# A change to a kernel

A Trainium2 kernel in raw Bass. Each change is traced through the code before it is run; then its result is given, and at the end why.

## The inputs

From the reference program:

~~~python
kernel_name = 'mk_adaln_d1_jaxref_r8_e23f24'
_drawn_inputs = setup_inputs
def setup_inputs(seed: int=0):
    np.random.seed(seed)
    _w = jnp.asarray
    def _L0_attn_setup():
        import jax, jax.numpy as jnp
        import numpy as np
        HIDDEN = 128
        B, S = (8, 256)
        key = jax.random.key(seed)
        k_in, k_w, k_b = jax.random.split(key, 3)
        inputs = jax.random.normal(k_in, (B, S, HIDDEN), dtype=jnp.float32)
        Wq = jax.random.normal(k_w, (HIDDEN, HIDDEN), dtype=jnp.float32) / np.sqrt(HIDDEN)
        bq = jax.random.normal(k_b, (HIDDEN,), dtype=jnp.float32) * 0.01
        return {'inputs': inputs, 'Wq': Wq, 'bq': bq}
    _L0_attn_in = _L0_attn_setup()
    def _L0_ffn_setup():
        import jax, jax.numpy as jnp
        import numpy as np
        B, S, H, FFN, E = (2, 256, 128, 512, 8)
        key = jax.random.key(seed)
        k0, k1, k2, k3 = jax.random.split(key, 4)
        return {'hidden_states': jax.random.normal(k0, (B, S, H), dtype=jnp.float32), 'Wr': jax.random.normal(k1, (H, E), dtype=jnp.float32) * 0.02, 'br': jnp.zeros((E,), dtype=jnp.float32), 'W1': jax.random.normal(k2, (E, H, FFN), dtype=jnp.float32) * 0.02, 'W2': jax.random.normal(k3, (E, FFN, H), dtype=jnp.float32) * 0.02}
    _L0_ffn_in = _L0_ffn_setup()
    _L0_c = _w((lambda *s: np.random.randn(*s).astype(np.float32) * 0.05)(16, 128))
    _L0_wmod = _w((lambda *s: np.random.randn(*s).astype(np.float32) * 0.05)(128, 6 * 128) * 128 ** (-0.5))
    _d = {'L0_attn_inputs': _L0_attn_in['inputs'], 'L0_attn_Wq': _L0_attn_in['Wq'], 'L0_attn_bq': _L0_attn_in['bq'], 'L0_ffn_Wr': _L0_ffn_in['Wr'], 'L0_ffn_br': _L0_ffn_in['br'], 'L0_ffn_W1': _L0_ffn_in['W1'], 'L0_ffn_W2': _L0_ffn_in['W2'], 'L0_c': _L0_c, 'L0_wmod': _L0_wmod}
    _x0 = _d['L0_attn_inputs']
    _d['L0_attn_inputs'] = jax.random.normal(jax.random.fold_in(jax.random.key(seed), 1), (16, 512, 128), dtype=_x0.dtype)
    del _x0
    return _d
def setup_inputs(seed=0):
    import zlib
    import numpy as np
    out = dict(_drawn_inputs(seed))
    spreads = {'L0_ffn_br': (0.0, 0.8)}
    factors = {'L0_attn_bq': 8.0, 'L0_ffn_Wr': 8.0, 'L0_ffn_W1': 7.475, 'L0_ffn_W2': 7.415}
    for name, (base, spread) in spreads.items():
        noise = np.random.default_rng([zlib.crc32(name.encode()), seed]).standard_normal(out[name].shape)
        drawn = base * np.exp(spread * noise) if base else spread * noise
        out[name] = jnp.asarray(drawn.astype(out[name].dtype))
    for name, factor in factors.items():
        out[name] = (out[name] * factor).astype(out[name].dtype)
    return out
~~~

## The kernel

This version passes the check below. Parts that the changes do not touch are left out, as marked.

~~~python
from collections import namedtuple
from contextlib import ExitStack
import concourse.bass as bass
from concourse import mybir
P = 128
F32 = mybir.dt.float32
F32R = mybir.dt.float32r
BF16 = mybir.dt.bfloat16
I32 = mybir.dt.int32
ALU = mybir.AluOpType
ACT = mybir.ActivationFunctionType
AX_X = mybir.AxisListType.X
EPS = 1e-5
PAYLOADS = 5
X_TILES = 6
Batch = namedtuple("Batch", "n p h q r x xr")
def batch_at(n):
    return Batch(n, n % 2, n // 2, n % PAYLOADS, n // PAYLOADS, n % X_TILES, n // X_TILES)
def adaln_block(nc, x_in, Wq, bq, Wr, br, W1, W2, c_in, wmod, out):
    B, S, H = x_in.shape
    E, _, F = W1.shape
    J = S // P
    KF = F // P
    N = B * S
    ROOT = float(H) ** -0.25
    ROW = 3 * H + 4
    ROW_X1, ROW_GATE, ROW_ID, ROW_PROB = H, 2 * H, 3 * H, 3 * H + 1
    TOK = 2 * P
    REGION = N + TOK
    FULL, HALVES = N // TOK, E - 1
    TILES = FULL + HALVES
    RING = 6
    EARLY = 2 * RING
    EARLY_AFTER = B - 6
    assert (EARLY_AFTER * S - E * (TOK - 1) + TOK - 1) // TOK >= EARLY
    REST = FULL - EARLY
    SEGS = 3 * E
    NO_TAIL = (N - E * (TOK - 1) + TOK - 1) // TOK
    assert EARLY + E <= NO_TAIL <= FULL
    assert H == P and J == 4 and F == 512
    rows_dram = nc.dram_tensor("sorted_rows", [E * REGION + TOK, ROW], F32).ap()
    gates_dram = nc.dram_tensor("stored_gates", [B, 2 * H], F32).ap()
    x_view = x_in.rearrange("b (p j) h -> b p (j h)", j=J)
    out_rows = out.rearrange("b s h -> (b s) h")
    with ExitStack() as ctx:
        def sb(name, shape, dt=F32):
            return ctx.enter_context(nc.sbuf_tensor(name, shape, dt))
        def sem(name):
            return ctx.enter_context(nc.semaphore(name))
        scores = [ctx.enter_context(nc.psum_tensor(f"scores{n}", [P, 512], F32)) for n in range(2)]
        flipped = [ctx.enter_context(nc.psum_tensor(f"flipped{n}", [P, 512], F32)) for n in range(2)]
        mixed = [ctx.enter_context(nc.psum_tensor(f"mixed{n}", [P, 512], F32)) for n in range(2)]
        side = [ctx.enter_context(nc.psum_tensor(f"side{n}", [P, 512], F32)) for n in range(2)]
        ident = sb("ident", [P, P])
        upper = sb("upper", [P, P], BF16)
        ones = sb("ones", [P, P], BF16)
        neg_half = sb("neg_half", [P, J])
        region_i = sb("region_i", [P, E + 1], I32)
        region = sb("region", [P, E + 1])
        order_i = sb("order_i", [P, E], I32)
        order = sb("order", [P, E])
        token_id = sb("token_id", [P, B * J], I32)
        tile_i = sb("tile_i", [1, TILES], I32)
        tile_no = sb("tile_no", [1, TILES])
        pad_rows = sb("pad_rows", [P, ROW])
        wq_sb = sb("wq_sb", [P, H])
        bq_sb = sb("bq_sb", [P, 1])
        bq_root = sb("bq_root", [P, 1])
        wr_sb = sb("wr_sb", [P, E])
        br_sb = sb("br_sb", [P, E])
        w1_parts = sb("w1_parts", [P, E, 2, F], F32R)
        up_slot = sb("up_slot", [P, 2, 2, F], F32R)
        down_slot = sb("down_slot", [P, 3, KF, H])
        w2_sb = sb("w2_sb", [P, E * F])
        cond = sb("cond", [B, H])
        cond_e = sb("cond_e", [B, H])
        cond_d = sb("cond_d", [B, H])
        cond_s = sb("cond_s", [B, H])
# ... lines 79 to 113 left out
        h2_t = sb("h2_t", [P, J * P])
        payload = sb("payload", [P, PAYLOADS, J, ROW])
        logit = sb("logit", [P, J * E])
# ... lines 117 to 224 left out
        den_ready = sem("den_ready")
        x1_ready = sem("x1_ready")
        ln2_stats = sem("ln2_stats")
        ln2_moments = sem("ln2_moments")
        var2_ready = sem("var2_ready")
        rstd2_ready = sem("rstd2_ready")
        xn2_ready = sem("xn2_ready")
        xn2_flipped = sem("xn2_flipped")
        h2t_ready = sem("h2t_ready")
        logits_ready = sem("logits_ready")
        logit_ready = sem("logit_ready")
        logit_e_ready = sem("logit_e_ready")
        route_link = sem("route_link")
        probability_ready = sem("probability_ready")
        mask_ready = sem("mask_ready")
        places_ready = sem("places_ready")
        place_link = sem("place_link")
        slots_ready = sem("slots_ready")
        seen_ready = sem("seen_ready")
        ids_ready = sem("ids_ready")
        h2_flipped = sem("h2_flipped")
        h2_ready = sem("h2_ready")
        scattered = [sem(f"scattered{n}") for n in range(PAYLOADS)]
        counts_ready = sem("counts_ready")
        early_counted = sem("early_counted")
        early_link = sem("early_link")
        early_ready = sem("early_ready")
        plan_link = sem("plan_link")
        plan_ready = sem("plan_ready")
        half_plan_ready = sem("half_plan_ready")
# ... lines 255 to 265 left out
        gated_ready = sem("gated_ready")
# ... lines 267 to 269 left out
        def wait(eng, s, value):
            if value > 0:
                eng.wait_ge(s, value)
        def real(b):
            return 0 <= b.n < B
        def attention_slots(slot):
            for k in range(-2, B):
                slot(k)
        def ffn_slots(slot, first):
            for k in range(first, TILES + 1):
                slot(k)
        def real_tile(t):
            return 0 <= t < TILES
        HALF_TILES = range(TILES - 2 * HALVES + 1, TILES, 2)
        def parts(t):
            return 1 if t in HALF_TILES else 2
        def halves_till(t):
            return sum(n < t for n in HALF_TILES)
        def scattered_till(t):
            return sum(16 * parts(n) for n in range(t % RING, t, RING))
        W1_SPLITS = {k: range(k * E // 2, (k + 1) * E // 2) for k in range(2)}
        block = ctx.enter_context(nc.Block())
        @block.sync
        def _(sp):
            def row(b):
                return slice(b.n, b.n + 1)
            def load_x(b):
                if not real(b):
                    return
                wait(sp, x1_ready, J * (b.n - X_TILES + 1))
                sp.dma_start(x_tile[:, b.x:b.x + 1, :, :].rearrange("p b j h -> p b (j h)"),
                             x_view[row(b)].rearrange("b p f -> p b f")
                             ).then_inc(x_loaded[b.x], 16)
            def load_gate1(b):
                if not real(b):
                    return
                wait(sp, v_ready, b.n - 1)
                sp.dma_start(gate1[:, b.p:b.p + 1, :], gates_dram[row(b), 0:H].unsqueeze(0).to_broadcast([P, 1, H])
                             ).then_inc(gate1_loaded[b.p], 16)
            def load_gate2(b):
                if not real(b):
                    return
                wait(sp, scattered[b.q], 16 * J * b.r)
                sp.dma_start(payload[:, b.q, :, ROW_GATE:ROW_GATE + H],
                             gates_dram[row(b), H:2 * H].unsqueeze(1).to_broadcast([P, J, H])
                             ).then_inc(gate2_loaded[b.q], 16)
# ... lines 316 to 322 left out
            def slot(k):
                load_x(batch_at(k + 4))
                load_gate2(batch_at(k))
                load_gate1(batch_at(k + 2))
                if k == -1:
                    sp.dma_start(w1_parts[:, :, 1, :].bitcast(F32), W1.rearrange("e h f -> h e f")
                                 ).then_inc(w1_loaded, 16)
                if k == B - 6:
                    sp.dma_start(w2_sb[:].rearrange("p (e k h) -> p e k h", e=E, k=KF),
                                 W2.rearrange("e (k p) h -> p e k h", p=P)).then_inc(w2_loaded, 16)
            def tile_at(first):
                return rows_dram[bass.ds(first, TOK), :].rearrange("(u p) r -> p u r", p=P)
            def load_early(t):
                wait(sp, y_ready, t - RING + 1)
                first = sp.value_load(early_row[0:1, t:t + 1], min_val=0, max_val=E * REGION)
                sp.dma_start(rows[:, t % RING, :, :], tile_at(first)).then_inc(rows_loaded[t % RING], 16)
            def load(t):
                wait(sp, y_ready, t - RING + 1)
                if parts(t) == 1:
                    n = halves_till(t)
                    first = sp.value_load(half_row[0:1, n:n + 1], min_val=0, max_val=E * REGION)
                    sp.dma_start(rows[:, t % RING, 0, :], rows_dram[bass.ds(first, P), :]
                                 ).then_inc(rows_loaded[t % RING], 16)
                else:
                    n = t - EARLY - halves_till(t)
                    first = sp.value_load(tile_row[0:1, n:n + 1], min_val=0, max_val=E * REGION)
                    sp.dma_start(rows[:, t % RING, :, :], tile_at(first)).then_inc(rows_loaded[t % RING], 16)
            def pad(e):
                first = sp.value_load(tail_row[0:1, e:e + 1], min_val=0, max_val=(E - 1) * REGION + N)
                sp.dma_start(tile_at(first), pad_rows[:].unsqueeze(1).to_broadcast([P, 2, ROW])
                             ).then_inc(tails_filled, 16)
# ... lines 354 to 356 left out
            sp.dma_start(rows_dram[E * REGION:, :].rearrange("(u p) r -> p u r", p=P),
                         pad_rows[:].unsqueeze(1).to_broadcast([P, 2, ROW])).then_inc(tails_filled, 16)
            for k in range(B - 2, B):
                slot(k)
            for n in range(PAYLOADS):
                sp.wait_ge(scattered[n], 16 * J * ((EARLY_AFTER - n + PAYLOADS - 1) // PAYLOADS))
            sp.wait_ge(early_ready, 1)
            for t in range(RING):
# ... lines 365 to 384 left out
        def _(pe):
            pe.wait_ge(s_silu, 1)
            pe.wait_ge(s_consts, 1)
            nc.tensor.transpose(side[0][:, 0:B], silu[:], ident[0:B, 0:B]).then_inc(s_silu_tp, 1)
            pe.wait_ge(s_silu_t, 1)
            pe.wait_ge(s_small2, 16)
            for n, part in enumerate((0, 1, 3, 4)):
                last = nc.tensor.matmul(side[1][:, n * B:(n + 1) * B], wmod_sb[:, part * H:(part + 1) * H],
                                        silu_t[:], start=True, stop=True)
            last.then_inc(s_cols, 1)
            for n, part in enumerate((2, 5)):
                last = nc.tensor.matmul(mixed[1][0:B, n * H:(n + 1) * H], silu_t[:],
                                        wmod_sb[:, part * H:(part + 1) * H], start=True, stop=True)
            last.then_inc(s_rowsp, 1)
            def flip_xn(b):
                if not real(b):
                    return
                pe.wait_ge(xn_ready, b.n + 1)
                if b.n == 0:
                    pe.wait_ge(s_dve0, 6)
                wait(pe, v_ready, b.n)
                for j in range(J):
                    last = nc.tensor.transpose(side[1][:, j * P:(j + 1) * P], xn[:, j, :], ident[:])
                last.then_inc(xn_flipped, 1)
            def project(b):
                if not real(b):
                    return
                pe.wait_ge(h_ready, b.n + 1)
                if b.n == 0:
                    pe.wait_ge(s_small, 64)
                nc.tensor.matmul(side[1][:], wq_sb[:], h_t[:], start=True, stop=True).then_inc(q_projected, 1)
            def flip_v(b):
                if not real(b):
                    return
                pe.wait_ge(q_ready, b.n + 1)
                pe.wait_ge(q_hi_ready, b.n + 1)
                for j in range(J):
                    last = nc.tensor.transpose(side[1][:, j * P:(j + 1) * P],
                                               q_t[:, b.p, j * P:(j + 1) * P], ident[:])
                last.then_inc(v_flipped, 1)
            def score(b, j):
                if not real(b):
                    return
                if j == 0:
                    pe.wait_ge(q_split, b.n + 1)
                wait(pe, exp_done, J * b.n + j - 1)
                mine = slice(j * P, (j + 1) * P)
                o = scores[j % 2][:]
                nc.tensor.matmul(o, q_lo[:, b.p, mine], q_hi[:, b.p, :], start=True, stop=False)
                nc.tensor.matmul(o, q_hi[:, b.p, mine], q_lo[:, b.p, :], start=False, stop=False)
                nc.tensor.matmul(o, q_hi[:, b.p, mine], q_hi[:, b.p, :], start=False, stop=True
                                 ).then_inc(scores_ready, 1)
            def flip_probs(b, j):
                if not real(b):
                    return
                pe.wait_ge(exp_done, J * b.n + j + 1)
                wait(pe, probs_t_ready, J * b.n + j - 1)
                for k in range(J):
                    last = nc.tensor.transpose(flipped[j % 2][:, k * P:(k + 1) * P],
                                               probs[:, j % 2, k * P:(k + 1) * P], ident[:])
                last.then_inc(probs_flipped, 1)
            def mix(b, j):
                if not real(b):
                    return
                pe.wait_ge(probs_t_ready, J * b.n + j + 1)
                if j == 0:
                    pe.wait_ge(v_ready, b.n + 1)
                wait(pe, x1_ready, J * b.n + j - 1)
                for k in range(J):
                    last = nc.tensor.matmul(mixed[j % 2][:, 0:H], probs_t[:, j % 2, k * P:(k + 1) * P],
                                            v_sb[:, b.p, k, :], start=(k == 0), stop=(k == J - 1))
                last.then_inc(attn_done, 1)
            def flip_xn2(b):
                if not real(b):
                    return
                pe.wait_ge(xn2_ready, b.n + 1)
                if b.n > 0:
                    pe.wait_ge(place_link, 3 * (b.n - 1) + 1)
                for j in range(J):
                    last = nc.tensor.transpose(side[0][:, j * P:(j + 1) * P], xn2[:, j, :], ident[:])
                last.then_inc(xn2_flipped, 1)
            def router(b):
                if not real(b):
                    return
                pe.wait_ge(h2t_ready, b.n + 1)
                for j in range(J):
                    last = nc.tensor.matmul(side[0][:, j * E:(j + 1) * E], h2_t[:, j * P:(j + 1) * P],
                                            wr_sb[:], start=True, stop=True)
                last.then_inc(logits_ready, 1)
            def flip_h2(b):
                if not real(b):
                    return
                pe.wait_ge(logit_ready, b.n + 1)
                for j in range(J):
                    last = nc.tensor.transpose(side[0][:, j * P:(j + 1) * P], h2_t[:, j * P:(j + 1) * P],
                                               ident[:])
                last.then_inc(h2_flipped, 1)
            def places(b):
                if not real(b):
                    return
                pe.wait_ge(mask_ready, b.n + 1)
                pe.wait_ge(seen_ready, b.n + 1)
                pe.wait_ge(h2_ready, b.n + 1)
                if b.n == EARLY_AFTER:
                    nc.tensor.matmul(side[0][:, J * E:J * E + E], ones[:], seen[:], start=True, stop=True)
                o = side[0][:, 0:J * E].rearrange("p (j e) -> p j e", e=E)
                nc.tensor.matmul(o, upper[:], mask[:], start=True, stop=False)
                nc.tensor.matmul(o, ones[:], seen[:].unsqueeze(1).to_broadcast([P, J, E]),
                                 start=False, stop=False)
                for d in range(1, J):
                    last = nc.tensor.matmul(o[:, d:J, :], ones[:], mask[:, 0:J - d, :],
                                            start=False, stop=(d == J - 1))
                last.then_inc(places_ready, 1)
            def flip_rows(t):
                if not real_tile(t):
                    return
                pe.wait_ge(rows_loaded[t % RING], 16 * (t // RING + 1))
                if t == 0:
                    pe.wait_ge(v_ready, B)
                wait(pe, f_split, t)
                for u in range(parts(t)):
                    last = nc.tensor.transpose(side[1][:, u * P:(u + 1) * P], rows[:, t % RING, u, 0:H], ident[:])
                last.then_inc(f_flipped, 1)
            def up(t):
                if not real_tile(t):
                    return
                pe.wait_ge(f_split, t + 1)
                pe.wait_ge(up_filled, t + 1)
                if t == 0:
                    pe.wait_ge(exp_done, B * J)
                if t == 1:
                    pe.wait_ge(probs_t_ready, B * J)
                wait(pe, gelu_done, 2 * (t - 1))
                width = P * parts(t)
                chunks = 512 // width
                for f in range(KF):
                    bank = (scores, flipped)[t % 2][f // chunks]
                    o = bank[:, (f % chunks) * width:(f % chunks + 1) * width]
                    hi = up_slot[:, t % 2, 0, f * P:(f + 1) * P]
                    lo = up_slot[:, t % 2, 1, f * P:(f + 1) * P]
                    nc.tensor.matmul(o, hi, f_lo[:, t % 2, 0:width], start=True, stop=False)
                    nc.tensor.matmul(o, lo, f_hi[:, t % 2, 0:width], start=False, stop=False)
                    last = nc.tensor.matmul(o, hi, f_hi[:, t % 2, 0:width], start=False, stop=True)
                    if f % chunks == chunks - 1:
                        last.then_inc(up_done, chunks // 2)
            def down(t):
                if not real_tile(t):
                    return
                pe.wait_ge(gelu_done, 2 * (t + 1))
                pe.wait_ge(down_filled, t + 1)
                if t == 0:
                    pe.wait_ge(x1_ready, B * J)
                wait(pe, gated_ready, 2 * (t - 1))
                for u in range(parts(t)):
                    for f in range(KF):
                        last = nc.tensor.matmul(mixed[t % 2][:, u * H:(u + 1) * H],
                                                hidden[:, t % 2, f, u * P:(u + 1) * P],
                                                down_slot[:, t % 3, f, :], start=(f == 0), stop=(f == KF - 1))
                last.then_inc(down_done, 1)
            def slot(k):
                before2, before, now, after, after2 = (batch_at(k + d) for d in range(-2, 3))
# ... lines 546 to 549 left out
                project(after)
                if ending:
                    flip_rows(0)
                score(now, 2)
                router(before2)
                flip_probs(now, 1)
                mix(now, 0)
                score(now, 3)
                flip_v(after)
                flip_h2(before2)
                if ending:
                    flip_rows(1)
                flip_probs(now, 2)
                mix(now, 1)
                score(after, 0)
                flip_probs(now, 3)
                places(before2)
                if ending:
                    up(0)
# ... lines 569 to 571 left out
            attention_slots(slot)
            def ffn_slot(k):
                flip_rows(k + 2)
                up(k + 1)
                down(k)
            last_but_one, last_one = batch_at(B - 2), batch_at(B - 1)
            mix(last_one, 3)
            router(last_but_one)
            down(0)
            flip_h2(last_but_one)
            up(1)
            places(last_but_one)
            flip_rows(2)
            down(1)
            flip_xn2(last_one)
            up(2)
            router(last_one)
            flip_rows(3)
            down(2)
            flip_h2(last_one)
            up(3)
            places(last_one)
            flip_rows(4)
            down(3)
            pe.wait_ge(seen_ready, B + 1)
            nc.tensor.matmul(side[0][:, 0:E], ones[:], seen[:], start=True, stop=True).then_inc(counts_ready, 1)
            flip_rows(5)
            up(4)
            ffn_slots(ffn_slot, 4)
        @block.scalar
        def _(act):
# ... lines 603 to 605 left out
            act.dma_start(bq_sb[:], bq.rearrange("(p a) -> p a", a=1)).then_inc(s_small, 16)
            act.dma_start(wr_sb[:], Wr).then_inc(s_small, 16)
            act.dma_start(br_sb[:], br.rearrange("(a e) -> a e", a=1).to_broadcast([P, E])).then_inc(s_small, 16)
            def normalize1(b):
                if not real(b):
                    return
                act.wait_ge(offset1_ready, b.n + 1)
                act.wait_ge(x_loaded[b.x], 16 * (b.xr + 1))
                wait(act, xn_flipped, b.n)
                for j in range(J):
                    last = nc.scalar.activation(xn[:, j, :], x_tile[:, b.x, j, :], ACT.Identity,
                                                bias=offset1[:, b.p, j:j + 1], scale=rstd1[:, b.p, j:j + 1])
                last.then_inc(xn_ready, 1)
            def input_t(b):
                if not real(b):
                    return
                act.wait_ge(xn_flipped, b.n + 1)
                if b.n == 0:
                    act.wait_ge(s_dve0, 6)
                wait(act, q_projected, b.n)
                col = slice(b.n, b.n + 1)
                nc.scalar.activation(h_t[:], side[1][:], ACT.Identity, bias=shift1[:, col],
                                     scale=scale1[:, col]).then_inc(h_ready, 1)
# ... lines 629 to 642 left out
            def exps(b, j):
                if not real(b):
                    return
                act.wait_ge(max_found, J * b.n + j + 1)
                wait(act, probs_flipped, J * b.n + j - 1)
                wait(act, x1_ready, J * (b.n - 2) + j + 1)
                c = b.p * J + j
                nc.scalar.activation(probs[:, j % 2, :], scores[j % 2][:], ACT.Exp, bias=row_max[:, c:c + 1],
                                     accum_out=den[:, c:c + 1]).then_inc(exp_done, 1)
            def copy_probs(b, j):
                if not real(b):
                    return
                act.wait_ge(probs_flipped, J * b.n + j + 1)
                wait(act, attn_done, J * b.n + j - 1)
                nc.scalar.activation(probs_t[:, j % 2, :], flipped[j % 2][:], ACT.Copy).then_inc(probs_t_ready, 1)
            def router_input(b):
                if not real(b):
                    return
                act.wait_ge(xn2_flipped, b.n + 1)
                wait(act, h2_flipped, b.n)
                col = slice(b.n, b.n + 1)
                nc.scalar.activation(h2_t[:], side[0][:], ACT.Identity, bias=shift2[:, col],
                                     scale=scale2[:, col]).then_inc(h2t_ready, 1)
            def ffn_input(b):
                if not real(b):
                    return
                act.wait_ge(h2_flipped, b.n + 1)
                wait(act, scattered[b.q], 16 * J * b.r)
                nc.scalar.activation(payload[:, b.q, :, 0:H], side[0][:].rearrange("p (j h) -> p j h", j=J),
                                     ACT.Copy).then_inc(h2_ready, 1)
            def logit_exp(b):
                if not real(b):
                    return
                act.wait_ge(logit_ready, b.n + 1)
                nc.scalar.activation(logit_e[:], logit[:], ACT.Exp, scale=-1.0).then_inc(logit_e_ready, 1)
            def split_w1_hi(e):
                act.wait_ge(w1_loaded, 16)
                nc.scalar.activation(w1_parts[:, e, 0, :], w1_parts[:, e, 1, :].bitcast(F32), ACT.Copy).then_inc(w1_half, 1)
            def split_hi(t):
                if not real_tile(t):
                    return
                act.wait_ge(f_flipped, t + 1)
                wait(act, up_done, 2 * (t - 1))
                nc.scalar.activation(f_hi[:, t % 2, 0:P * parts(t)], side[1][:, 0:P * parts(t)], ACT.Copy).then_inc(f_hi_ready, 1)
            def gelu(t):
                if not real_tile(t):
                    return
                if parts(t) == 1:
                    act.wait_ge(up_done, 2 * t + 2)
                    act.wait_ge(down_done, t - 1)
                    nc.scalar.activation(hidden[:, t % 2, :, 0:P], (scores, flipped)[t % 2][0][:].rearrange(
                        "p (f t) -> p f t", f=KF), ACT.Gelu).then_inc(gelu_done, 2)
                    return
                for half in range(2):
                    act.wait_ge(up_done, 2 * t + half + 1)
                    if half == 0:
                        wait(act, down_done, t - 1)
                    nc.scalar.activation(hidden[:, t % 2, 2 * half:2 * half + 2, :].rearrange("p f t -> p (f t)"),
                                         (scores, flipped)[t % 2][half][:], ACT.Gelu).then_inc(gelu_done, 1)
            def slot(k):
                before2, before, now, after, after2 = (batch_at(k + d) for d in range(-2, 3))
                ending = k == B - 1
                exps(now, 1)
                copy_probs(now, 0)
                query(after)
                if ending:
                    split_hi(0)
                exps(now, 2)
                copy_probs(now, 1)
                logit_exp(before2)
                exps(now, 3)
                ffn_input(before2)
                if ending:
                    split_hi(1)
                copy_probs(now, 2)
                normalize1(after2)
                exps(after, 0)
                copy_probs(now, 3)
                if ending:
                    gelu(0)
                input_t(after2)
                router_input(before)
                for e in W1_SPLITS.get(k, ()):
                    split_w1_hi(e)
            attention_slots(slot)
            def ffn_slot(k):
                split_hi(k + 2)
                gelu(k + 1)
            last_but_one, last_one = batch_at(B - 2), batch_at(B - 1)
            logit_exp(last_but_one)
            ffn_input(last_but_one)
            gelu(1)
            split_hi(2)
            router_input(last_one)
            gelu(2)
            split_hi(3)
            logit_exp(last_one)
            ffn_input(last_one)
            gelu(3)
            split_hi(4)
            ffn_slots(ffn_slot, 3)
        @block.vector
        def _(dve):
            def ln1(b):
                if not real(b):
                    return
                wait(dve, x_loaded[b.x], 16 * (b.xr + 1))
                for j in range(J):
                    nc.vector.bn_stats(stats1[:, b.p, j, :], x_tile[:, b.x, j, :]).then_inc(ln1_stats, 1)
                for j in range(J):
                    wait(dve, ln1_stats, J * b.n + j + 1)
                    nc.vector.bn_aggr(moments1[:, b.p, j, :], stats1[:, b.p, j, :]).then_inc(ln1_moments, 1)
            def variance1(b):
                if not real(b):
                    return
                dve.wait_ge(ln1_moments, J * b.n + J)
                nc.vector.tensor_scalar_mul(neg_mean1[:, b.p, :], moments1[:, b.p, :, 0], -1.0)
                nc.vector.tensor_scalar_add(var1[:, b.p, :], moments1[:, b.p, :, 1], EPS).then_inc(var1_ready, 1)
# ... lines 761 to 793 left out
            def split_q(b):
                if not real(b):
                    return
                dve.wait_ge(q_hi_ready, b.n + 1)
                nc.vector.scalar_tensor_tensor(q_lo[:, b.p, :], q_t[:, b.p, :], ROOT, q_hi[:, b.p, :].bitcast(F32),
                                               ALU.mult, ALU.subtract).then_inc(q_split, 1)
            def values(b):
                if not real(b):
                    return
                dve.wait_ge(v_flipped, b.n + 1)
                dve.wait_ge(gate1_loaded[b.p], 16 * (b.h + 1))
                nc.vector.tensor_tensor(v_sb[:, b.p, :, :], side[1][:].rearrange("p (j h) -> p j h", j=J),
                                        gate1[:, b.p, :].unsqueeze(1).to_broadcast([P, J, H]), ALU.mult
                                        ).then_inc(v_ready, 1)
            def find_max(b, j):
                if not real(b):
                    return
                dve.wait_ge(scores_ready, J * b.n + j + 1)
                c = b.p * J + j
                nc.vector.tensor_reduce(row_max[:, c:c + 1], scores[j % 2][:], AX_X, ALU.max, negate=True
                                        ).then_inc(max_found, 1)
            def invert_den(b, pair):
                if not real(b):
                    return
                dve.wait_ge(exp_done, J * b.n + 2 * pair + 2)
                c = b.p * J + 2 * pair
                nc.vector.reciprocal(den_inv[:, c:c + 2], den[:, c:c + 2]).then_inc(den_ready, 1)
            def residual(b, j):
                if not real(b):
                    return
                if j == 0:
                    wait(dve, scattered[b.q], 16 * J * b.r)
                dve.wait_ge(den_ready, 2 * b.n + j // 2 + 1)
                dve.wait_ge(attn_done, J * b.n + j + 1)
                c = b.p * J + j
                nc.vector.scalar_tensor_tensor(payload[:, b.q, j, ROW_X1:ROW_X1 + H], mixed[j % 2][:, 0:H], den_inv[:, c:c + 1],
                                               x_tile[:, b.x, j, :], ALU.mult, ALU.add).then_inc(x1_ready, 1)
            def ln2_stats_of(b, j):
                if not real(b):
                    return
                wait(dve, x1_ready, J * b.n + j + 1)
                nc.vector.bn_stats(stats2[:, b.p, j, :], payload[:, b.q, j, ROW_X1:ROW_X1 + H]).then_inc(ln2_stats, 1)
            def ln2_moments_of(b, j):
                if not real(b):
                    return
                wait(dve, ln2_stats, J * b.n + j + 1)
                nc.vector.bn_aggr(moments2[:, b.p, j, :], stats2[:, b.p, j, :]).then_inc(ln2_moments, 1)
                if j == J - 1:
                    dve.wait_ge(ln2_moments, J * b.n + J)
                    nc.vector.tensor_scalar_add(var2[:, b.p, :], moments2[:, b.p, :, 1], EPS).then_inc(var2_ready, 1)
            def normalize2(b, js):
                if not real(b):
                    return
                dve.wait_ge(rstd2_ready, b.n + 1)
                wait(dve, xn2_flipped, b.n)
                for j in js:
                    last = nc.vector.tensor_scalar(xn2[:, j, :], payload[:, b.q, j, ROW_X1:ROW_X1 + H], moments2[:, b.p, j, 0:1],
                                                   rstd2[:, b.p, j:j + 1], ALU.subtract, ALU.mult)
                if js[-1] == J - 1:
                    last.then_inc(xn2_ready, 1)
            def add_bias(b):
                if not real(b):
                    return
                dve.wait_ge(logits_ready, b.n + 1)
                nc.vector.tensor_tensor(logit[:].rearrange("p (j e) -> p j e", e=E),
                                        side[0][:, 0:J * E].rearrange("p (j e) -> p j e", e=E),
                                        br_sb[:].unsqueeze(1).to_broadcast([P, J, E]), ALU.add
                                        ).then_inc(logit_ready, 1)
            def wide(a):
                return a.unsqueeze(2).to_broadcast([P, J, E])
            def choose(b, part):
                if not real(b):
                    return
                at_expert = logit_d[:].rearrange("p (j e) -> p j e", e=E)
                if part == 0:
                    dve.wait_ge(logit_e_ready, b.n + 1)
                    nc.vector.tensor_scalar_add(logit_d[:], logit_e[:], 1.0).then_inc(route_link, 1)
                else:
                    dve.wait_ge(route_link, 5 * b.n + part)
                if part == 1:
                    nc.vector.tensor_reduce(least_d[:], at_expert, AX_X, ALU.min).then_inc(route_link, 1)
                if part == 2:
                    nc.vector.tensor_tensor(at_max[:], at_expert, wide(least_d[:]), ALU.is_equal
                                            ).then_inc(route_link, 1)
                    wait(dve, scattered[b.q], 16 * J * b.r)
                    nc.vector.reciprocal(payload[:, b.q, :, ROW_PROB], least_d[:]).then_inc(probability_ready, 1)
                if part == 3:
                    nc.vector.tensor_tensor(ranked[:], at_max[:], order[:].unsqueeze(1).to_broadcast([P, J, E]),
                                            ALU.mult).then_inc(route_link, 1)
                if part == 4:
                    nc.vector.tensor_reduce(rank_max[:], ranked[:], AX_X, ALU.max).then_inc(route_link, 1)
                if part == 5:
                    nc.vector.tensor_tensor(mask[:], ranked[:], wide(rank_max[:]), ALU.is_equal
                                            ).then_inc(mask_ready, 1)
            def choose_slots(b, part):
# ... lines 889 to 902 left out
                if part == 2:
                    dve.wait_ge(place_link, 3 * b.n + 3)
                    wait(dve, scattered[b.q], 16 * J * b.r)
                    with nc.allow_low_precision("row numbers below 2^24 are exact"):
                        nc.vector.tensor_reduce(slots[:, b.q * J:(b.q + 1) * J], placed[:], AX_X, ALU.add
# ... lines 908 to 910 left out
            def load_offset(t):
                if t in offsets or not real_tile(t):
                    return
                n = halves_till(t)
                if t < EARLY:
                    mine = early_weights[0:1, t:t + 1]
                elif parts(t) == 1:
                    mine = half_weights[0:1, n:n + 1]
                else:
                    mine = tile_weights[0:1, t - EARLY - n:t - EARLY - n + 1]
                offsets[t] = dve.value_load(mine, min_val=0, max_val=(E - 1) * F)
            def fill_slots(t):
                if not real_tile(t):
                    return
                if t == EARLY:
                    dve.wait_ge(plan_ready, 1)
                if t == HALF_TILES[0]:
                    dve.wait_ge(half_plan_ready, 1)
                load_offset(t)
                w = offsets[t]
                wait(dve, up_done, 2 * (t - 1))
                nc.vector.tensor_copy(up_slot[:, t % 2, :, :].rearrange("p s f -> p (s f)"),
                                      w1_parts[:].rearrange("p e s f -> p (e s f)")[:, bass.ds(w * 2, 2 * F)]
                                      ).then_inc(up_filled, 1)
                wait(dve, down_done, t - 2)
                nc.vector.tensor_copy(down_slot[:, t % 3, :, :].rearrange("p f h -> p (f h)"),
                                      w2_sb[:, bass.ds(w, F)]).then_inc(down_filled, 1)
                if t + 1 not in (EARLY, HALF_TILES[0]):
                    load_offset(t + 1)
            def split_lo(t):
                if not real_tile(t):
                    return
                dve.wait_ge(f_hi_ready, t + 1)
                nc.vector.tensor_sub(f_lo[:, t % 2, 0:P * parts(t)], side[1][:, 0:P * parts(t)],
                                     f_hi[:, t % 2, 0:P * parts(t)].bitcast(F32)
                                     ).then_inc(f_split, 1)
            def finish(t):
                if not real_tile(t):
                    return
                r = t % RING
                dve.wait_ge(down_done, t + 1)
                n = parts(t)
                for u in range(n):
                    nc.vector.scalar_tensor_tensor(gated[:, t % 2, u, :], mixed[t % 2][:, u * H:(u + 1) * H],
                                                   rows[:, r, u, ROW_PROB:ROW_PROB + 1],
                                                   rows[:, r, u, ROW_GATE:ROW_GATE + H], ALU.mult, ALU.mult
                                                   ).then_inc(gated_ready, 2 // n)
                dve.wait_ge(gated_ready, 2 * (t + 1))
                wait(dve, y_scattered[r], scattered_till(t))
                nc.vector.tensor_copy(tokens[:, r, 0:n], rows[:, r, 0:n, ROW_ID].bitcast(I32)).then_inc(tokens_kept, 1)
                nc.vector.tensor_tensor(y_out[:, r, 0:n, :], gated[:, t % 2, 0:n, :],
                                        rows[:, r, 0:n, ROW_X1:ROW_X1 + H], ALU.add).then_inc(y_ready, 1)
            linked = [0]
            def early_step_of(ins):
                linked[0] += 1
                ins.then_inc(early_link, 1)
                dve.wait_ge(early_link, linked[0])
# ... lines 968 to 1066 left out
            def step(ins):
                done[0] += 1
                ins.then_inc(plan_link, 1)
                dve.wait_ge(plan_link, done[0])
# ... lines 1071 to 1140 left out
            def ffn_slot(k):
                fill_slots(k + 2)
                split_lo(k + 2)
                finish(k - 1)
# ... lines 1145 to 1153 left out
                choose(last_but_one, part)
            normalize2(last_one, (0, 1))
            normalize2(last_one, (2, 3))
            fill_slots(2)
            for part in range(3):
                choose_slots(last_but_one, part)
            split_lo(2)
            finish(0)
            fill_slots(3)
            add_bias(last_one)
            finish(1)
            split_lo(3)
            for part in range(6):
                choose(last_one, part)
            fill_slots(4)
            for part in range(3):
                choose_slots(last_one, part)
            split_lo(4)
            finish(2)
            fill_slots(5)
# ... lines 1174 to 1182 left out
        def _(pool):
            nc.gpsimd.memset(ident[:], 0.0).then_inc(s_pool, 1)
            nc.gpsimd.memset(upper[:], 1.0).then_inc(s_pool, 1)
            nc.gpsimd.memset(ones[:], 1.0)
# ... lines 1187 to 1197 left out
            nc.gpsimd.iota(pad_rows[:, ROW_ID:ROW].bitcast(I32), pattern=[[0, ROW - ROW_ID]], base=N,
                           channel_multiplier=0).then_inc(s_pad0, 2)
            nc.gpsimd.memset(payload[:, :, :, ROW_ID:ROW], 0.0).then_inc(s_pool, 1)
            pool.wait_ge(s_pool, 4)
            def invert1(b):
                if not real(b):
                    return
                pool.wait_ge(var1_ready, b.n + 1)
                nc.gpsimd.tensor_tensor(rstd1[:, b.p, :], var1[:, b.p, :], neg_half[:], ALU.pow
                                        ).then_inc(rstd1_ready, 1)
                pool.wait_ge(rstd1_ready, b.n + 1)
                nc.gpsimd.tensor_tensor(offset1[:, b.p, :], neg_mean1[:, b.p, :], rstd1[:, b.p, :], ALU.mult
                                        ).then_inc(offset1_ready, 1)
            def invert2(b):
                if not real(b):
                    return
                pool.wait_ge(var2_ready, b.n + 1)
                nc.gpsimd.tensor_tensor(rstd2[:, b.p, :], var2[:, b.p, :], neg_half[:], ALU.pow
                                        ).then_inc(rstd2_ready, 1)
            def token_ids(b):
                if not real(b):
                    return
                wait(pool, scattered[b.q], 16 * J * b.r)
                nc.gpsimd.tensor_copy(payload[:, b.q, :, ROW_ID].bitcast(I32), token_id[:, b.n * J:(b.n + 1) * J]
                                      ).then_inc(ids_ready, 1)
            def scatter(b):
# ... lines 1224 to 1228 left out
                pool.wait_ge(probability_ready, b.n + 1)
                pool.wait_ge(h2_ready, b.n + 1)
                for j in range(J):
                    c = b.q * J + j
                    nc.gpsimd.indirect_dma_start(
                        rows_dram, bass.IndirectOffsetOnAxis(ap=slots[:, c:c + 1], axis=0),
                        payload[:, b.q, j, :], None).then_inc(scattered[b.q], 16)
            def split_w1_lo(e):
                pool.wait_ge(w1_half, e + 1)
                nc.gpsimd.tensor_sub(w1_parts[:, e, 1, :], w1_parts[:, e, 1, :].bitcast(F32),
                                     w1_parts[:, e, 0, :].bitcast(F32)
                                     ).then_inc(w1_split, 1)
            def slot(k):
                before2, before, after2 = batch_at(k - 2), batch_at(k - 1), batch_at(k + 2)
                invert1(after2)
                invert2(before)
                token_ids(before2)
                for e in W1_SPLITS.get(k, ()):
                    split_w1_lo(e)
                scatter(before2)
            attention_slots(slot)
            def write_out(t):
                if not real_tile(t):
                    return
                wait(pool, y_ready, t + 1)
                for u in range(parts(t)):
                    nc.gpsimd.indirect_dma_start(
                        out_rows, bass.IndirectOffsetOnAxis(ap=tokens[:, t % RING, u:u + 1], axis=0),
                        y_out[:, t % RING, u, :], None, bounds_check=N - 1, oob_is_err=False
                    ).then_inc(y_scattered[t % RING], 16)
            def ffn_slot(k):
                write_out(k - 1)
# ... lines 1261 to 1267 left out
_INS = ["L0_attn_inputs", "L0_attn_Wq", "L0_attn_bq", "L0_ffn_Wr", "L0_ffn_br", "L0_ffn_W1", "L0_ffn_W2", "L0_c",
        "L0_wmod"]
def kernel(**inputs):
# ... lines 1271 to 1276 left out
    for name in _INS:
        a = _np.ascontiguousarray(inputs[name])
        arrays[f"in_{name}_dram"] = a
        args.append(nc.dram_tensor(f"in_{name}_dram", a.shape, _mybir.dt.from_np(a.dtype), kind="ExternalInput").ap())
    shape = arrays["in_L0_attn_inputs_dram"].shape
    args.append(nc.dram_tensor("out_0_dram", shape, _mybir.dt.float32, kind="ExternalOutput").ap())
# ... lines 1283 to 1286 left out
~~~

## The check

Each version is built for the chip and then run in the instruction-level simulator with its race detector on. The run must end, and the outputs must be finite and agree with the reference within bounds. A version can fail by a data race, a semaphore race, a deadlock, NaN or inf, wrong values, a read of memory that it has not written, or a refusal by the build. The simulator fills memory that was never written with NaN and refuses most reads of bytes that still belong to an earlier tile.

## Change 1, to the kernel above

~~~diff
--- before.py
+++ after.py
@@ -51,7 +51,8 @@
         flipped = [ctx.enter_context(nc.psum_tensor(f"flipped{n}", [P, 512], F32)) for n in range(2)]
         mixed = [ctx.enter_context(nc.psum_tensor(f"mixed{n}", [P, 512], F32)) for n in range(2)]
         side = [ctx.enter_context(nc.psum_tensor(f"side{n}", [P, 512], F32)) for n in range(2)]
-        ident = sb("ident", [P, P])
+        ident_wr = sb("ident_wr", [P, P + E])
+        ident = ident_wr[:, 0:P]
         upper = sb("upper", [P, P], BF16)
         ones = sb("ones", [P, P], BF16)
         neg_half = sb("neg_half", [P, J])
@@ -66,7 +67,7 @@
         wq_sb = sb("wq_sb", [P, H])
         bq_sb = sb("bq_sb", [P, 1])
         bq_root = sb("bq_root", [P, 1])
-        wr_sb = sb("wr_sb", [P, E])
+        wr_sb = ident_wr[:, P:P + E]
         br_sb = sb("br_sb", [P, E])
         w1_parts = sb("w1_parts", [P, E, 2, F], F32R)
         up_slot = sb("up_slot", [P, 2, 2, F], F32R)
@@ -231,7 +232,7 @@
         xn2_ready = sem("xn2_ready")
         xn2_flipped = sem("xn2_flipped")
         h2t_ready = sem("h2t_ready")
-        logits_ready = sem("logits_ready")
+        h2_routed = sem("h2_routed")
         logit_ready = sem("logit_ready")
         logit_e_ready = sem("logit_e_ready")
         route_link = sem("route_link")
@@ -242,7 +243,7 @@
         slots_ready = sem("slots_ready")
         seen_ready = sem("seen_ready")
         ids_ready = sem("ids_ready")
-        h2_flipped = sem("h2_flipped")
+        h2_part_ready = sem("h2_part_ready")
         h2_ready = sem("h2_ready")
         scattered = [sem(f"scattered{n}") for n in range(PAYLOADS)]
         counts_ready = sem("counts_ready")
@@ -287,6 +288,10 @@
             return sum(n < t for n in HALF_TILES)
         def scattered_till(t):
             return sum(16 * parts(n) for n in range(t % RING, t, RING))
+        def h2_bank(j):
+            if j == J - 1:
+                return mixed[1][:, 2 * H:3 * H + E]
+            return side[0][:, j * (H + E):(j + 1) * (H + E)]
         W1_SPLITS = {k: range(k * E // 2, (k + 1) * E // 2) for k in range(2)}
         block = ctx.enter_context(nc.Block())
         @block.sync
@@ -450,6 +455,9 @@
                 if j == 0:
                     pe.wait_ge(v_ready, b.n + 1)
                 wait(pe, x1_ready, J * b.n + j - 1)
+                if j == 1:
+                    wait(pe, logit_ready, b.n - 1)
+                    wait(pe, h2_part_ready, b.n - 1)
                 for k in range(J):
                     last = nc.tensor.matmul(mixed[j % 2][:, 0:H], probs_t[:, j % 2, k * P:(k + 1) * P],
                                             v_sb[:, b.p, k, :], start=(k == 0), stop=(k == J - 1))
@@ -468,17 +476,13 @@
                     return
                 pe.wait_ge(h2t_ready, b.n + 1)
                 for j in range(J):
-                    last = nc.tensor.matmul(side[0][:, j * E:(j + 1) * E], h2_t[:, j * P:(j + 1) * P],
-                                            wr_sb[:], start=True, stop=True)
-                last.then_inc(logits_ready, 1)
-            def flip_h2(b):
-                if not real(b):
-                    return
-                pe.wait_ge(logit_ready, b.n + 1)
-                for j in range(J):
-                    last = nc.tensor.transpose(side[0][:, j * P:(j + 1) * P], h2_t[:, j * P:(j + 1) * P],
-                                               ident[:])
-                last.then_inc(h2_flipped, 1)
+                    if j == J - 1:
+                        pe.wait_ge(x1_ready, min(J * (b.n + 2), J * B))
+                        if b.n == B - 1:
+                            pe.wait_ge(gated_ready, 4)
+                    last = nc.tensor.matmul(h2_bank(j), h2_t[:, j * P:(j + 1) * P], ident_wr[:],
+                                            start=True, stop=True)
+                last.then_inc(h2_routed, 1)
             def places(b):
                 if not real(b):
                     return
@@ -556,7 +560,6 @@
                 mix(now, 0)
                 score(now, 3)
                 flip_v(after)
-                flip_h2(before2)
                 if ending:
                     flip_rows(1)
                 flip_probs(now, 2)
@@ -578,7 +581,6 @@
             mix(last_one, 3)
             router(last_but_one)
             down(0)
-            flip_h2(last_but_one)
             up(1)
             places(last_but_one)
             flip_rows(2)
@@ -588,7 +590,6 @@
             router(last_one)
             flip_rows(3)
             down(2)
-            flip_h2(last_one)
             up(3)
             places(last_one)
             flip_rows(4)
@@ -659,17 +660,22 @@
                 if not real(b):
                     return
                 act.wait_ge(xn2_flipped, b.n + 1)
-                wait(act, h2_flipped, b.n)
+                wait(act, h2_routed, b.n)
                 col = slice(b.n, b.n + 1)
                 nc.scalar.activation(h2_t[:], side[0][:], ACT.Identity, bias=shift2[:, col],
                                      scale=scale2[:, col]).then_inc(h2t_ready, 1)
+            def ffn_input_part(b):
+                if not real(b):
+                    return
+                act.wait_ge(h2_routed, b.n + 1)
+                wait(act, scattered[b.q], 16 * J * b.r)
+                nc.scalar.activation(payload[:, b.q, J - 1, 0:H], h2_bank(J - 1)[:, 0:H], ACT.Copy
+                                     ).then_inc(h2_part_ready, 1)
             def ffn_input(b):
                 if not real(b):
                     return
-                act.wait_ge(h2_flipped, b.n + 1)
-                wait(act, scattered[b.q], 16 * J * b.r)
-                nc.scalar.activation(payload[:, b.q, :, 0:H], side[0][:].rearrange("p (j h) -> p j h", j=J),
-                                     ACT.Copy).then_inc(h2_ready, 1)
+                nc.scalar.activation(payload[:, b.q, 0:J - 1, 0:H], side[0][:, 0:(J - 1) * (H + E)].rearrange(
+                    "p (j h) -> p j h", j=J - 1)[:, :, 0:H], ACT.Copy).then_inc(h2_ready, 1)
             def logit_exp(b):
                 if not real(b):
                     return
@@ -709,6 +715,7 @@
                     split_hi(0)
                 exps(now, 2)
                 copy_probs(now, 1)
+                ffn_input_part(before2)
                 logit_exp(before2)
                 exps(now, 3)
                 ffn_input(before2)
@@ -729,6 +736,7 @@
                 split_hi(k + 2)
                 gelu(k + 1)
             last_but_one, last_one = batch_at(B - 2), batch_at(B - 1)
+            ffn_input_part(last_but_one)
             logit_exp(last_but_one)
             ffn_input(last_but_one)
             gelu(1)
@@ -736,6 +744,7 @@
             router_input(last_one)
             gelu(2)
             split_hi(3)
+            ffn_input_part(last_one)
             logit_exp(last_one)
             ffn_input(last_one)
             gelu(3)
@@ -854,10 +863,11 @@
             def add_bias(b):
                 if not real(b):
                     return
-                dve.wait_ge(logits_ready, b.n + 1)
-                nc.vector.tensor_tensor(logit[:].rearrange("p (j e) -> p j e", e=E),
-                                        side[0][:, 0:J * E].rearrange("p (j e) -> p j e", e=E),
-                                        br_sb[:].unsqueeze(1).to_broadcast([P, J, E]), ALU.add
+                dve.wait_ge(h2_routed, b.n + 1)
+                nc.vector.tensor_tensor(logit[:, (J - 1) * E:J * E], h2_bank(J - 1)[:, H:H + E], br_sb[:], ALU.add)
+                nc.vector.tensor_tensor(logit[:, 0:(J - 1) * E].rearrange("p (j e) -> p j e", e=E),
+                                        side[0][:, 0:(J - 1) * (H + E)].rearrange("p (j h) -> p j h", j=J - 1)[:, :, H:H + E],
+                                        br_sb[:].unsqueeze(1).to_broadcast([P, J - 1, E]), ALU.add
                                         ).then_inc(logit_ready, 1)
             def wide(a):
                 return a.unsqueeze(2).to_broadcast([P, J, E])
~~~

### Trace

**Step 1. Diff, hunk by hunk.**
- `ident_wr` [P, 136] replaces two SBUF tensors. `ident` is columns 0:128 and `wr_sb` is columns 128:136.
- Semaphore `logits_ready` becomes `h2_routed`; `h2_flipped` becomes `h2_part_ready`.
- `h2_bank(j)`: side[0] columns 136j to 136j+136 for j = 0..2, and mixed[1] columns 256:392 for j = 3.
- `mix`: for j == 1, new waits on `logit_ready` and `h2_part_ready` at b.n-1.
- `router`: four matmuls against `ident_wr`. Before j = 3 it waits on `x1_ready`, and for b.n == B-1 also on `gated_ready` 4. `flip_h2` and its three calls go.
- `router_input` waits on `h2_routed`.
- ACT: new `ffn_input_part` reads mixed[1]; `ffn_input` reads three side[0] pieces with no wait of its own. Three calls are added.
- DVE: `add_bias` becomes two tensor_tensor ops, on mixed[1] and side[0].

**Step 2. Shapes and legality.** Each matmul has a [128,128] stationary operand and a [128,136] moving operand, giving 136 fp32 columns. Side[0] is used up to column 408 and mixed[1] up to 392, both inside 512, so each output stays in one bank. Contraction over H gives h2 transposed by identity in the first 128 columns and h2·Wr in the last 8. The reads `[:, :, 0:H]` and `[:, :, H:H + E]` take those pieces. Each DVE op has one PSUM input and one SBUF input. The values are right.

**Step 3. Who fills `ident_wr`?** Gpsimd memsets `ident[:]` and the ACT queue loads `wr_sb[:]`, in disjoint columns. PE waits `s_consts` 1 at its start and `s_small` 64 in `project` of batch 0, before any router. That wait previously covered `wr_sb` too. The final identity build is in left-out lines, but the name and columns persist. Closed.

**Step 4. Does j = 3 of the router disturb attention data in mixed[1]?** The four matmuls of one `mix` call are adjacent on PE, and the Trainium skill's PSUM page says matmuls complete in program order, so no group is open when `start=True` clears the bits. Data outside the output remains. For b = 0 in slot 2 the wait is x1_ready >= 8, the residuals of batches 0 and 1; for b = 7 in slot 9 it is 36; for b = 14 and 15 it is min(...) = 64. The last mixed[1] user before slot k's router is `mix(before, 3)`, whose residual is count 4k, equal to J*(b+2). No DVE read of mixed[1] can overlap the write. Closed, apart from the placement of `residual(before, 3)` in the DVE slot, which is left out.

**Step 5. Does the next `mix` overwrite the j = 3 result too early?** `mix(b, 1)` requires logit_ready and h2_part_ready of b-1, meaning batches 0..b-2. At b = 2 that is 1, batch 0, exactly the one routed in slot 2. Both readers of it are done. For the tail, `down(1)` waits gelu_done 4; ACT runs `ffn_input_part(last_but_one)` and `logit_exp(last_but_one)`, which waits for logit_ready 15, before `gelu(1)`. Closed.

**Step 6. Does `ffn_input` lack a wait?** Its ACT predecessors `ffn_input_part(b)` and `logit_exp(b)` wait for h2_routed b+1, the scattered slot, and logit_ready b+1. The second also puts it after DVE's read of side[0]. `places` waits on mask_ready and h2_ready, so it overwrites side[0] after both. Closed.

**Step 7. Can ACT and DVE read mixed[1] together?** `ffn_input_part(b)` and the first op of `add_bias(b)` both start from h2_routed b+1, and nothing orders them. The Trainium skill's PSUM page says even read against read on one bank and quadrant collides when simultaneous. In the steady slot ACT reaches it only after `exps(now, 2)` and `copy_probs(now, 1)`, so overlap depends on timing and on the left-out DVE slot. This is a possible bank conflict, not certain.

**Step 8. Two ops in `add_bias`.** Only the second increments logit_ready. The VectorE queue is strict FIFO by the PSUM page, and both ops write disjoint `logit` columns. ACT reads `logit` after the second completes. No fault is shown here.

**Step 9. The last batch and `gated_ready`.** Why is 4 required? `down(1)` writes mixed[1] columns 0:256, overlapping nothing in 256:392 but using the same bank, and DVE's `finish(1)` reads it. With TILES = 32 + 7 = 39, HALF_TILES starts at 26, so tiles 0 and 1 have two parts; each `finish` adds 1 twice. `finish(0)` brings gated_ready to 2 and `finish(1)` to 4.

The printed PE tail is `down(1)`, `flip_xn2(last_one)`, `up(2)`, `router(last_one)`. There j = 3 stops on `pe.wait_ge(gated_ready, 4)`, before `last.then_inc(h2_routed, 1)`, which would make h2_routed 16.

The printed DVE tail is `finish(0)`, `fill_slots(3)`, `add_bias(last_one)`, `finish(1)`. The diff has no hunk there. `add_bias(last_one)` executes `dve.wait_ge(h2_routed, 16)`.

**Step 10. Can anything break that wait?** PE needs 4, and DVE has issued only the two increments of `finish(0)`. The other two sit behind DVE's own wait for h2_routed 16. Only `router` increments h2_routed, once per batch, and 15 earlier batches give 15. The other printed engines increment neither semaphore. Before the change `router(last_one)` had no gated_ready wait, so `add_bias` could precede `finish(1)`. The cycle is PE router → DVE finish(1) → DVE add_bias → PE router. It needs no special timing.

**Step 11. Remaining tail.** ACT would also stop at `ffn_input_part(last_one)` on h2_routed 16. `down(3)` stands behind `gelu(3)` and both last-batch readers; it is never reached.

**Step 12. Weighing.** The cycle of steps 9 and 10 is certain on every schedule that reaches the tail. The concurrent mixed[1] reads of step 7 could be met earlier but only if they overlap and are reported. The forecast is that the run stops with PE waiting on gated_ready 4 and DVE waiting on h2_routed 16.

Verdict before the run: it deadlocks (chance of passing: 2 in 100).

### Result

The version failed with a data race.

~~~text
PsumBankConflict: PSUM bank conflict (core 0): Activation READ(mixed1) and the earlier DVE READ(mixed1) both use PSUM bank 5, partitions 0-31, and nothing orders them: the earlier instruction is DVE instruction #116 and engine Activation is only synchronized with DVE instructions through #115.
Prior Instruction I-4973 : DVE TensorTensor wait:S[h2_routed]>=1 out=[dt.float32@logit_set+24:[[32, 128], [1, 8]]] in=[dt.float32@mixed1_set+384:[[512, 128], [1, 8]], dt.float32@br_sb_set:[[8, 128], [1, 8]]] op=AluOpType.add 
Current Instruction I-3775 : ACT Activation wait:S[h2_routed]>=1 out=[dt.float32@payload_set+1164:[[7760, 128], [1, 128]]] in=[dt.float32@mixed1_set+256:[[512, 128], [1, 128]], 0, 1, 0] func=ActivationFunctionType.Copy  update:S[h2_part_ready]++1
~~~

## Trying a fix

Step 7 found this: bank 5 is `mixed[1]`, I-4973 the first `add_bias` op (DVE #116), I-3775 `ffn_input_part`, both on `h2_routed` >= 1. ACT must wait for `logit_ready`. Steps 9 and 10 found the hidden tail deadlock; `finish(1)` must precede `add_bias(last_one)`.

~~~diff
--- before.py
+++ after.py
@@ -669,4 +669,5 @@
                     return
                 act.wait_ge(h2_routed, b.n + 1)
+                act.wait_ge(logit_ready, b.n + 1)
                 wait(act, scattered[b.q], 16 * J * b.r)
                 nc.scalar.activation(payload[:, b.q, J - 1, 0:H], h2_bank(J - 1)[:, 0:H], ACT.Copy
@@ -1171,6 +1172,6 @@
             finish(0)
             fill_slots(3)
+            finish(1)
             add_bias(last_one)
-            finish(1)
             split_lo(3)
             for part in range(6):
~~~

`logit_ready` b+1 follows both DVE ops, and `logit_exp` already waited for it next, so ACT gains no new cycle. `finish(1)` needs only `down(1)`, which precedes `router(last_one)` on PE, and brings `gated_ready` to 4. The main risk is the left-out DVE tail: `residual(last_one, 3)` must precede `add_bias(last_but_one)`, or `x1_ready` 64 deadlocks. That order is likely. Chance of passing: 85 in 100.

The patched version passed the check.

The pass confirms that waiting on `logit_ready` closes the race; it holds ACT's mixed[1] copy until both `add_bias` ops are done, although only the first of them reads mixed[1]. The kept `h2_routed` wait is redundant. The swap removes the cycle of steps 9 and 10, but no run tested it alone. The forecast's guess about the left-out `residual(last_one, 3)` fits the pass. The patched version was not run on a chip.

## Why change 1 failed

The Trainium skill's PSUM page gives the rule: two engines may not use one bank and quadrant together, reads against reads included, even on disjoint columns. The first kernel was protected by `flip_h2`, which waited on `logit_ready` before the `h2_flipped` increment that released ACT. For the tail, a wait must not need an increment that stands behind its own dependents. On a chip, overlapping reads mostly return wrong data.

The trace in hindsight. Step 7 had the exact pair and wrote "nothing orders them", then called it "a possible bank conflict, not certain". Step 12 ranked it below the deadlock because it would be met "only if they overlap and are reported". That assumed the check needs a simultaneous access, but its race detector reports what nothing orders. The order of `exps(now, 2)` and `copy_probs(now, 1)` before the ACT read supplies no wait on DVE's `add_bias` read, and the pair stands from batch 0, long before the tail.

The cycle of steps 9 and 10 is sound on the printed lines. The race stopped the run first, so the deadlock itself was not run. The patched version does not have it, because it puts `finish(1)` ahead of `add_bias(last_one)`.

Step 11 named the wrong stop for ACT. In the printed ACT tail `split_hi(3)` comes before `ffn_input_part(last_one)` and waits for `f_flipped` 4, which `flip_rows(3)` gives. `flip_rows(3)` stands behind `router(last_one)` on PE, so in the deadlock ACT would stop at `split_hi(3)`.

To carry over. When a change lets one PE semaphore release both an ACT and a DVE read of one PSUM bank and quadrant, look for a wait that orders the two reads, even on disjoint columns. A pair that nothing orders in the first batch ranks ahead of a certain deadlock in the tail.
